# A change to a kernel

A Trainium2 kernel in Tile. Each change is traced through the code before it is run; then its result is given, and at the end why.

## The inputs

The reference program's inputs, by name, type and shape:

~~~text
x: float32 [8192, 32]
src: int32 [262144]
dst: int32 [262144]
edge_attr_32: float32 [262144, 32]
edge_attr_4: float32 [262144, 4]
edge_type_64: int32 [262144]
edge_weight: float32 [262144]
L0_gnn_weight: float32 [64, 32, 32]
L3_gnn_W1: float32 [32, 64]
L3_gnn_b1: float32 [64]
L3_gnn_W2: float32 [64, 256]
L3_gnn_b2: float32 [256]
L3_gnn_si_w0: float32 [8, 8]
L3_gnn_si_w1: float32 [8, 8]
~~~

## The kernel

This version passes the check below. Parts that the changes do not touch are left out, as marked.

~~~python
from contextlib import ExitStack
import numpy as np
import concourse.bacc as bacc
import concourse.bass as bass
import concourse.tile as tile
from concourse import mybir
from concourse._compat import with_exitstack
from concourse.bass_utils import run_bass_kernel_spmd
from concourse.masks import make_identity
FP = mybir.dt.float32
BF = mybir.dt.bfloat16
I32 = mybir.dt.int32
AF = mybir.ActivationFunctionType
OP = mybir.AluOpType
AX = mybir.AxisListType
PSUM = bass.MemoryType.PSUM
DRAM = bass.MemoryType.DRAM
P = 128
N = 8192
E = 262144
D = 32
R = 64
NB = N // P
EPS = 1e-5
ALPHA = 0.25
C110 = 1.0 / np.sqrt(3.0)
SI = 1.0 / np.sqrt(8.0)
TT = E // P
GT = 8
GG = TT // GT
WS = N // GG
WT = 32
LC = 8
NC = E // P
TG = 4
GE = TG * P
NPAD = NB * GE
NSLOT = E + NPAD
NG = NSLOT // GE
SG = 8
NSG = NG // SG
ST = SG * TG
NT = NSLOT // P
W = 40
BC = 16
CH = 64
CC = 512
NCC = P * D // CC
class Flow:
    def __init__(self, tc, engine, name):
        self.e, self.n, self.seen = engine, 0, {}
        self.sem = tc.alloc_semaphore(f"{name}_done")
    def after(self, *marks):
        for sem, n in filter(None, marks):
            if self.seen.get(id(sem), 0) < n:
                self.e.wait_ge(sem, n)
                self.seen[id(sem)] = n
        return self.e
    def mark(self, ins):
        ins.then_inc(self.sem, 1)
        self.n += 1
        self.seen_self = self.n
        return (self.sem, self.n)
class Landing:
    def __init__(self, tc, name):
        self.sem, self.n = tc.alloc_semaphore(name), 0
    def add(self, ins):
        ins.then_inc(self.sem, 16)
        self.n += 16
        return (self.sem, self.n)
    def mark(self):
        return (self.sem, self.n)
MS = 64
RG = 4
NU = N // 8
CB = 256
AW = 41200
U8 = mybir.dt.uint8
@with_exitstack
def in_order(ctx: ExitStack, tc, x, a, w0, w1, b1, w2, si, keep):
    nc = tc.nc
    dram = ctx.enter_context(tc.tile_pool(name="fdram", bufs=1, space=DRAM))
    const = ctx.enter_context(tc.tile_pool(name="fconst", bufs=1))
    pool = ctx.enter_context(tc.tile_pool(name="fps", bufs=1, space=PSUM))
    m = {}
    m["ytab"] = dram.tile([N * R, D], FP, name="fytab")
    m["xtab"] = dram.tile([N, D], FP, name="fxtab")
    m["hist"] = dram.tile([GG + 4, 8, 16], FP, name="fhist")
    m["amat"] = dram.tile([P, NU * 512], FP, name="famat")
    m["cmat"] = dram.tile([P, NU * 512], U8, name="fcmat")
    def sb(name, shape, dt=FP):
        m[name] = const.tile(shape, dt, name="f_" + name)
    sb("x_b", [P, NB, D])
    for name, dt in (("src", I32), ("row", I32), ("rel", FP)):
        sb(name, [P, TT], dt)
    sb("ident", [P, P])
    sb("shift", [P, 10 * WS])
    sb("iota_s", [P, P])
    sb("iota_b", [P, 16], BF)
    sb("stack", [P, D])
    sb("upper", [P, P])
    sb("small", [P, 8])
    sb("lnf", [P, 3, LC * D])
    sb("lns", [P, 4, LC])
    sb("arena", [P, AW])
    m["bank"] = pool.tile([P, 8, 512], FP, name="bank")
    res = keep.tile([P, NB, D], FP, name="x_a")
    m["x_a"] = res
    bad = keep.tile([1, 1], I32, name="bad")
    with tc.tile_critical():
        raw_layers(tc, x, a, w0, w1, b1, w2, si, m, bad)
    return res, bad
def raw_layers(tc, x, a, w0, w1, b1, w2, si, m, bad):
    nc = tc.nc
    PE, V, A, G, S = (Flow(tc, e, n) for e, n in ((nc.tensor, "pe"), (nc.vector, "dve"), (nc.scalar, "act"),
                                                  (nc.gpsimd, "pool"), (nc.sync, "sp")))
    bank, arena = m["bank"], m["arena"]
    x_a, x_b, src, row, rel = (m[k] for k in ("x_a", "x_b", "src", "row", "rel"))
    ident, shift, stack, small = (m[k] for k in ("ident", "shift", "stack", "small"))
    iota_s = m["iota_s"]
    ytab, xtab, hist, amat, cmat = (m[k] for k in ("ytab", "xtab", "hist", "amat", "cmat"))
    class Carve:
        def __init__(self, at=0):
            self.at = at
        def __call__(self, *shape, dt=FP, parts=P):
            n = int(np.prod(shape))
            words = n // {BF: 2, U8: 4}.get(dt, 1)
            v = arena[:parts, self.at:self.at + words]
            if dt != FP:
                v = v.bitcast(dt)
            self.at += words
            assert self.at <= AW, self.at
            if len(shape) == 2:
                v = v.rearrange("p (a b) -> p a b", b=shape[1])
            elif len(shape) == 3:
                v = v.rearrange("p (a b c) -> p a b c", b=shape[1], c=shape[2])
            elif len(shape) == 4:
                v = v.rearrange("p (a b c d) -> p a b c d", b=shape[1], c=shape[2], d=shape[3])
            return v
    def load(q, sem, dest, source):
        return Landing(tc, sem).add(q.e.dma_start(dest, source))
    def now(f):
        return (f.sem, f.n)
    def own(f, ins):
        mk = f.mark(ins)
        f.after(mk)
        return mk
    cut = Carve()
    meta_l = cut(P, 32, dt=BF)
    meta_k = cut(P, 32, dt=BF)
    meta_w = cut(P, 32)
    oh_l = cut(2, 16, P)
    oh_k = cut(2, 16, 2, 64)
    st_a = cut(2, 4, 2, 256)
    st_c = cut(2, 4, 2, 256, dt=U8)
    cut(1024)
    xg = cut(4, WT, D)
    oh = cut(4, GT, P, dt=BF)
    xp = cut(4, GT, 3, D, dt=BF)
    xr = cut(2, GT * D)
    win = cut(GG, D)
    end0 = cut.at
    cut = Carve(8192)
    rg = cut(64, MS, 3)
    rgi = rg.rearrange("p a b c -> p (a b c)").bitcast(I32).rearrange("p (a b c) -> p a b c", b=MS, c=3)
    cut = Carve(8192)
    nxt = cut(TT, dt=I32)
    base = cut(GG, GT, dt=I32)
    cut = Carve()
    oh_lo = cut(16 * GT, 16, 16, dt=BF)
    oh_hi = [cut(8 * GT, 16, 8, dt=BF)]
    dg = cut
    dg4, pre, idx, idx2 = dg(4, 64), dg(2, 64), dg(64, dt=I32), dg(64, dt=I32)
    NY = 5
    ys = cut(NY, 4, 512)
    w0_s = cut(R * D)
    xT = cut(NB // 4, P)
    oh_hi.append(cut(8 * GT, 16, 8, dt=BF))
    mask = cut(16, 16)
    c16 = cut(16, 16)
# ... lines 181 to 183 left out
    digits = x_b.rearrange("p d f -> p (d f)")
    hi_b = digits[:, 0:TT // 2].bitcast(BF)
    lo_b = digits[:, TT // 2:TT].bitcast(BF)
    iota = bank[:, 7, 0:P]
    w_ps = bank[:, 7, P:2 * P]
    x_ps = bank[:, 7, 2 * P:2 * P + GT * D]
    dsti = rel.bitcast(I32)
    x_in = load(A, "ld_xt", xT.rearrange("p j n -> p (j n)"), a["xT"])
    w_ld = Landing(tc, "ld_w0")
# ... lines 193 to 200 left out
    zm = V.mark(V.e.memset(z, 0.0))
    g2 = G.mark(G.e.iota(base, pattern=[[WS, GG], [0, GT]], base=-WS, channel_multiplier=0))
    g0 = G.mark(G.e.iota(iota_s, pattern=[[1, P]], base=0, channel_multiplier=0,
                         allow_small_or_imprecise_dtypes=True))
    own(G, G.e.memset(ident, 0.0))
    g1 = G.mark(G.e.affine_select(out=ident, in_=ident, compare_op=OP.not_equal, fill=1.0, base=0,
# ... lines 207 to 212 left out
    own(G, G.e.affine_select(out=mask, in_=mask, compare_op=OP.is_ge, fill=0.0, base=0,
                             pattern=[[0, 16], [-8, 16]], channel_multiplier=1))
    g4 = G.mark(G.e.affine_select(out=mask, in_=mask, compare_op=OP.is_ge, fill=0.0, base=7,
                                  pattern=[[0, 16], [8, 16]], channel_multiplier=-1))
    nm = G.mark(G.e.iota(node, pattern=[[1, 64]], base=0, channel_multiplier=64,
                         allow_small_or_imprecise_dtypes=True))
    eps, ok = small[:, 0:1], small[:, 2:6]
    V.e.memset(eps, EPS)
    V.e.memset(small[:, 1:2], 1.0)
    V.after(g0)
    V.e.tensor_copy(m["iota_b"], iota_s[:, 0:16])
    V.e.tensor_copy(iota, iota_s)
    V.after(g1, z0)
    V.e.tensor_copy(ids, ident)
    for q in range(4):
# ... lines 228 to 230 left out
    def beginnings():
        bf, xi = base.rearrange("p g t -> p (g t)"), x_a.rearrange("p d f -> p (d f)").bitcast(I32)
        V.after(dst_in, g2)
        own(V, V.e.tensor_tensor(bf, dsti, bf, op=OP.subtract))
        own(V, V.e.tensor_scalar(xi, bf, 15, None, op0=OP.bitwise_and))
        own(V, V.e.tensor_copy(lo_b.rearrange("p (n t g) -> p n t g", t=GT, g=16),
                               xi.rearrange("p (n g t) -> p n t g", t=GT, g=16)))
        own(V, V.e.tensor_scalar(xi, bf, 4, None, op0=OP.arith_shift_right))
        V.e.tensor_copy(hi_b.rearrange("p (n t g) -> p n t g", t=GT, g=16),
                        xi.rearrange("p (n g t) -> p n t g", t=GT, g=16))
        V.after(nxt_in)
        own(V, V.e.tensor_tensor(nxt, dsti, nxt, op=OP.is_gt))
        V.e.tensor_reduce(ok[:, 2:3], nxt, AX.X, OP.max)
        own(V, V.e.tensor_copy(rel, bf))
        for c in range(16):
            V.e.tensor_scalar(oh_lo[:, :, c, :], lo_b.rearrange("p (k g) -> p k g", g=16), float(c), None, op0=OP.is_equal)
        for h in range(2):
            n = 1024
            begun[h] = V.mark(V.e.tensor_tensor(oh_hi[h].rearrange("p k g c -> p (k g) c"),
                                                m["iota_b"][:, None, 0:8].to_broadcast([P, n, 8]),
                                                hi_b[:, n * h:n * (h + 1), None].to_broadcast([P, n, 8]), op=OP.is_equal))
        S.after(zm)
        h_ld = Landing(tc, "st_hist")
# ... lines 254 to 260 left out
        for k in range(8):
            PE.after(begun[k // 4], cm)
            for h in range(2):
                n = 2 * k + h
                for t in range(GT):
                    ins = PE.e.matmul(counts[:, h], oh_hi[n // 8][:, n % 8 * GT + t].rearrange("p g c -> p (g c)"),
                                      oh_lo[:, n * GT + t].rearrange("p c g -> p (c g)"),
# ... lines 268 to 293 left out
        vm = own(V, V.e.tensor_sub(pre[:, 1 - f, :], pre[:, f, :], deg))
# ... lines 295 to 327 left out
    def indirect(dest, table, ix):
        return G.e.indirect_dma_start(out=dest, out_offset=None, in_=table,
                                      in_offset=bass.IndirectOffsetOnAxis(ap=ix, axis=0))
# ... lines 331 to 336 left out
    for j in range(NB // 4):
        for c in range(4):
# ... lines 339 to 342 left out
            for h in range(2):
# ... lines 344 to 350 left out
                Q = A if busy or h == 0 else V
# ... lines 352 to 360 left out
    TP = 8
    g_ld = [[Landing(tc, f"gath{k}_{n}") for n in range(WT // TP)] for k in range(4)]
    LAG = 2
# ... lines 364 to 384 left out
    def normalize(l, c, acc, pm, x_in, x_out, x3=None):
# ... lines 386 to 391 left out
        vm = V.mark(V.e.tensor_sub(yc, y, lns[:, 1, :, None].to_broadcast([P, LC, D])))
        A.after(vm)
        V.after(A.mark(A.e.activation(sq, yc, AF.Square)))
        A.after(V.mark(V.e.tensor_reduce(lns[:, 2], sq, AX.X, OP.add)))
# ... lines 396 to 407 left out
        if l == 2:
            S.after(ln_last[0])
            x_st.add(S.e.dma_start(xtab.rearrange("(d p) f -> p d f", p=P)[:, ds, :], xo))
        return read
    def windows(c, acc, free):
        d0 = c * LC
# ... lines 414 to 424 left out
        for n, (j, lo, hi) in enumerate(todo):
            g0 = 4 * (d0 + lo) + j
            ins = PE.e.matmul(acc[:, lo * D:hi * D].rearrange("p (d f) -> p d f", f=D),
                              shift[:, P - WS * j:2 * P - WS * j], wv[:, g0 // 4:g0 // 4 + hi - lo, g0 % 4, :],
                              start=(n == 0), stop=(n == len(todo) - 1))
        return PE.mark(ins)
    def ready(c):
        return min(GG, 4 * (LC * (c + 1) - 1) + 5)
    def one_hot(o, t, n):
        return V.e.tensor_tensor(o, iota[:, None, :].to_broadcast([P, n, P]),
                                 rel[:, t:t + n, None].to_broadcast([P, n, P]), op=OP.is_equal)
    def slots():
        V.after(nm, begun["rec"])
        keyi, key = rgi[:, :, :, 1], rg[:, :, :, 1]
        srci, srcf = rgi[:, :, :, 0], rg[:, :, :, 0]
        hold = Carve(4096)(64, MS)
        holdi = hold.rearrange("p a b -> p (a b)").bitcast(I32).rearrange("p (a b) -> p a b", b=MS)
        own(V, V.e.tensor_copy(key, keyi))
        V.e.tensor_scalar(holdi, srci, 7, None, op0=OP.arith_shift_right)
        own(V, V.e.tensor_tensor(key, key, node[:, :, None].to_broadcast([P, 64, MS]), op=OP.subtract))
        own(V, V.e.tensor_scalar(key, key, 0.0, 1000.0, op0=OP.not_equal, op1=OP.mult))
        own(V, V.e.tensor_scalar(srci, srci, 127, None, op0=OP.bitwise_and))
        V.e.tensor_copy(srcf, srci)
        own(V, V.e.tensor_copy(hold, holdi))
        vm = V.mark(V.e.tensor_tensor(key, key, hold, op=OP.add))
        PE.after(vm)
        free = [None] * 4
        n = 0
        for f, dest in ((0, meta_l), (1, meta_k), (2, meta_w)):
            for k4 in range(8):
                b = n % 4
                n += 1
                PE.after(free[b])
                for k in range(4):
                    kp = 4 * k4 + k
                    ins = PE.e.transpose(bank[:, 3 + b, k * P:(k + 1) * P],
                                         rg[:, 2 * kp:2 * kp + 2, :, f].rearrange("p h s -> p (h s)"), ident)
                pm = PE.mark(ins)
                A.after(pm)
                free[b] = A.mark(A.e.activation(dest[:, :, 4 * k4:4 * k4 + 4].rearrange("p n k -> p k n"),
                                                bank[:, 3 + b, :].rearrange("p (k n) -> p k n", n=P), AF.Copy))
        return now(A)
    acc_free = [None]
    oh_used = [None, None]
# ... lines 469 to 471 left out
    units = [0]
    def matrices(i):
        b, pp, k0 = i % 2, i // 2, 16 * (i % 2)
        WB = 8
        if i % WB == 0:
            n = min(WB * 16, CB * 16 - i * 16)
            V.after(now(V))
            own(V, V.e.tensor_copy(w_ps[:, 0:n], meta_w.rearrange("p n k -> p (n k)")[:, i * 16:i * 16 + n]))
        V.after(oh_used[b])
        own(V, V.e.tensor_tensor(oh_k[:, b, :, 0, :], iota[:, None, 0:64].to_broadcast([P, 16, 64]),
                                 meta_k[:, pp, k0:k0 + 16, None].to_broadcast([P, 16, 64]), op=OP.is_equal))
        V.e.tensor_tensor(oh_l[:, b], iota[:, None, :].to_broadcast([P, 16, P]),
                          meta_l[:, pp, k0:k0 + 16, None].to_broadcast([P, 16, P]), op=OP.is_equal)
        wo = (i % WB) * 16
        vm = V.mark(V.e.tensor_tensor(oh_k[:, b, :, 1, :], oh_k[:, b, :, 0, :],
                                      w_ps[:, wo:wo + 16, None].to_broadcast([P, 16, 64]), op=OP.mult))
        PE.after(vm)
        for q in range(4):
            bk = [2 + (2 * units[0] + h) % 5 for h in range(2)]
            PE.after(*(bank_free[b5] for b5 in bk))
            for j in range(4):
                for h in range(2):
                    hs_ = slice(64 * h, 64 * h + 64)
                    ins = PE.e.matmul(bank[:, bk[h], P * j:P * (j + 1)],
                                      oh_l[hs_, b, 4 * q + j, :], oh_k[hs_, b, 4 * q + j].rearrange("p c s -> p (c s)"),
                                      start=True, stop=True)
            pm = PE.mark(ins)
            A.after(pm, st_ld[b].mark() if q == 0 and st_ld[b].n else None)
            for h in range(2):
                sjc = bank[:, bk[h], :].rearrange("p (j c s) -> p c s j", c=2, s=64)
                A.e.activation(st_c[:, b, q, h].rearrange("p (s j) -> p s j", j=4), sjc[:, 0], AF.Copy)
                bank_free[bk[h]] = am = A.mark(A.e.activation(st_a[:, b, q, h].rearrange("p (s j) -> p s j", j=4), sjc[:, 1], AF.Copy))
            units[0] += 1
        oh_used[b] = pm
        S.after(am)
        st_ld[b].add(S.e.dma_start(amat[:, 2048 * i:2048 * (i + 1)], st_a[:, b].rearrange("p u h c -> p (u h c)")))
        st_ld[b].add(S.e.dma_start(cmat[:, 2048 * i:2048 * (i + 1)], st_c[:, b].rearrange("p u h c -> p (u h c)")))
    NS = TT // WT
    NO = 4
    oh_free = [None] * NO
    agg_free = [freed[0], freed[0]]
    G.after(r0, *y_done)
    V.after(*y_done)
    PE.after(*freed)
    FIRST = 8
    made = 0
    done = 0
    per = 4
    AHEAD = 12
    landed = {}
    sums_of = {}
    made_at = [None]
    upper16 = -65536
    def fetch_rows(g, h, let):
        if g < GG:
            G.after(let)
            gathers(ytab, row, g * GT // WT, g * GT % WT + h * GT // 2, GT // 2)
            if h == 1:
                landed[g] = under_way[-1]
    def parts(g):
        k, t0, u = g * GT // WT % 4, g * GT % WT, g % 4
        xv = xg[:, k, t0:t0 + GT, :].rearrange("p t f -> p (t f)")
        r = xr[:, g % 2]
        pi = x_ps.bitcast(I32)
        part = [xp[:, u, :, c, :] for c in range(3)]
        tf = lambda v: v.rearrange("p (t f) -> p t f", f=D)
        V.after(landed[g], prev_parts[0])
        own(V, V.e.tensor_scalar(pi, xv.bitcast(I32), upper16, None, op0=OP.bitwise_and))
        V.e.tensor_copy(part[0], tf(x_ps))
        taken[k][g % 4] = own(V, V.e.tensor_tensor(r, xv, x_ps, op=OP.subtract))
        own(V, V.e.tensor_scalar(pi, r.bitcast(I32), upper16, None, op0=OP.bitwise_and))
        V.e.tensor_copy(part[1], tf(x_ps))
        prev_parts[0] = V.mark(V.e.tensor_tensor(part[2], tf(r), tf(x_ps), op=OP.subtract))
        return prev_parts[0]
    def bank_out(n):
        V.after(sums_of[per * n + per - 1])
        agg_free[n % 2] = vm = V.mark(V.e.tensor_reduce(
            win[:, per * n:per * (n + 1), :], bank[:, n % 2, 0:per * 3 * D].rearrange("p (g c f) -> p g f c", c=3, f=D),
            AX.X, OP.add))
        return vm
    prev_parts = [None]
    for g in range(AHEAD):
        for h in range(2):
            fetch_rows(g, h, None)
    for g in range(GG + 2):
        if g >= 2 and (g - 2) % per == per - 1:
            vm = bank_out((g - 2) // per)
            while done < NB // LC and ready(done) <= g - 1:
                acc = bank[:, (g - 2) // per % 2, 0:LC * D]
                agg_free[(g - 2) // per % 2] = vm = normalize(0, done, acc, windows(done, acc, (vm,)), x_a, x_b)
                done += 1
        if g >= GG:
            continue
        h, bk, c = g % NO, (g // per) % 2, g % per
        if g == FIRST // 2:
            V.after(slots(), x_in)
        V.after(oh_free[h])
        one_hot(oh[:, h], g * GT, GT)
        PE.after(parts(g))
        if c == 0:
            PE.after(agg_free[bk])
        for t in range(GT):
            ins = PE.e.matmul(bank[:, bk, 3 * c * D:3 * (c + 1) * D], oh[:, h, t, :],
                              xp[:, g % 4, t].rearrange("p c f -> p (c f)"), start=(t == 0), stop=(t == GT - 1))
        oh_free[h] = sums_of[g] = PE.mark(ins)
        fetch_rows(g + AHEAD, 0, sums_of[g])
        if g >= FIRST:
            upto = min(CB, (g - FIRST + 1) * CB // (GG - FIRST - 4))
            while made < upto:
                matrices(made)
# ... lines 582 to 585 left out
    cut = Carve()
    buf = [cut(16384), cut(16384)]
    x3 = cut(NB, 3 * D, dt=BF)
    sums = cut(2, 512)
    TOP = cut.at
# ... lines 591 to 602 left out
    u8 = [buf[0][:, 8192 * k:8192 * (k + 1)].bitcast(U8) for k in range(2)]
    ring = [buf[1][:, 4096 * k:4096 * (k + 1)].bitcast(BF) for k in range(4)]
    def bring(n):
        if n < len(seq):
            l, c = seq[n]
            b = n % 2
            if l == 1:
                S.after(*(last_made if n == 0 else end if n == 1 else (buf_free[b],)))
                land[n] = m_ld[b].add(S.e.dma_start(buf[b], amat[:, c * 16384:(c + 1) * 16384]))
            else:
                S.after(buf_free[0], *(cast.get(c - 2, [None])[-1] or ()))
                land[n] = c_ld[c % 2].add(S.e.dma_start(u8[c % 2], cmat[:, c * 32768:(c + 1) * 32768]))
# ... lines 615 to 630 left out
    def self_part(j):
        xv = x_b[:, 4 * j:4 * j + 4, :].rearrange("p d f -> p (d f)")
        u = j % 2
        if j == 0:
            V.after(si_in)
            own_part[0] = V.mark(V.e.tensor_scalar(sis, si_s, float(SI), None, op0=OP.mult))
        PE.after(ln_last[0], zf[u], own_part[0])
        tm = PE.mark(PE.e.transpose(bank[:, 4 + u, 0:P], xv, ident))
        A.after(tm)
        zx_in[j] = A.mark(A.e.activation(zx[:, u], bank[:, 4 + u, 0:P], AF.Copy))
    def self_rest(j):
        xv = x_b[:, 4 * j:4 * j + 4, :].rearrange("p d f -> p (d f)")
        u = j % 2
        PE.after(zx_in[j], zf[1 - u])
        V.after(PE.mark(PE.e.matmul(bank[:, 6, 0:P], zx[:, u], sis, start=True, stop=True)))
        zf[u] = V.mark(V.e.tensor_add(z[:, 4 * j:4 * j + 4, :].rearrange("p d f -> p (d f)"), bank[:, 6, 0:P], xv))
# ... lines 647 to 661 left out
    SHARE = (0, 48, 104, 128)
# ... lines 663 to 740 left out
    cut = Carve()
# ... lines 742 to 753 left out
    a1 = cut(8, 8)
    vm = cut(2, WT, 3, 8)
    MW = 344
    NP, NO = 6, 6
# ... lines 758 to 760 left out
    red = cut(2, 4, 8)
    oh = cut(NO, 4, P)
    r1 = cut(24)
    assert cut.at <= TOP
    S.after(*free)
    V.after(*free)
    c_ld = Landing(tc, "ld_c")
    for q in range(4):
        c_ld.add(S.e.dma_start(w1_s[q * D:(q + 1) * D, :], w1))
    for h in range(2):
# ... lines 771 to 777 left out
    NQ = TT // 4
    G.after(x_st.mark())
    batch = {}
    def fetch(s):
        k = s % 3
        S.after(ef_free[k], sh_free[k])
        e_in = e_ld[k].add(S.e.dma_start(ef[:, k], a["ea32"][:, 2 * s:2 * s + 2, :]))
        s_in = s_ld[k].add(S.e.dma_start(sh[:, k].rearrange("p t c -> p (t c)"),
                                         a["ea4"][:, 4 * s * WT:4 * (s + 1) * WT]))
        batch[s] = dict(e=e_in, s=s_in)
    AHEAD = 8
    rows = {}
    factor = {}
    def fetch_rows(q):
        if q < NQ:
            G.after(quad.get(q - AHEAD, {}).get("w"))
            rows[q // 2] = gathers(xtab, src, q // 8, q % 8 * 4, 4)
# ... lines 795 to 829 left out
    def w_bank():
        k = nxt[0] % 2
        nxt[0] += 1
        return k, bank[:, 3 + 2 * k:5 + 2 * k, :].rearrange("p b (h c) -> p (b h) c", c=256)
# ... lines 834 to 880 left out
        ins = None
# ... lines 882 to 937 left out
def any_order(ctx: ExitStack, tc, x, src, dst, ea32, ea4, et, ew, w0, w1, b1, w2, si, out):
    nc = tc.nc
    V, A, G, T = nc.vector, nc.scalar, nc.gpsimd, nc.tensor
    dram = ctx.enter_context(tc.tile_pool(name="dram", bufs=1, space=DRAM))
    const = ctx.enter_context(tc.tile_pool(name="const", bufs=1))
    recs = dram.tile([NSLOT, W], FP, name="recs")
    ytab = dram.tile([N * R, D], FP, name="ytab")
    xtabs = [dram.tile([N, D], FP, name=f"xtab{i}") for i in range(3)]
    parts = [dram.tile([NG, P, D], FP, name=f"parts{i}") for i in range(4)]
    ident = const.tile([P, P], FP, name="ident")
    make_identity(nc, ident)
    iota_n = const.tile([P, P], FP, name="iota_n")
    G.iota(iota_n, pattern=[[1, P]], base=0, channel_multiplier=0, allow_small_or_imprecise_dtypes=True)
    iota_p = const.tile([P, 1], FP, name="iota_p")
    G.iota(iota_p, pattern=[[0, 1]], base=0, channel_multiplier=1, allow_small_or_imprecise_dtypes=True)
    eps = const.tile([P, 1], FP, name="eps")
    V.memset(eps, EPS)
    ones_f = const.tile([P, P], FP, name="ones_f")
    V.memset(ones_f, 1.0)
    gsel = const.tile([P, 5, NB], FP, name="gsel")
    with ExitStack() as ph:
        big = ph.enter_context(tc.tile_pool(name="big", bufs=1))
        wk = ph.enter_context(tc.tile_pool(name="wk", bufs=2))
        rp = ph.enter_context(tc.tile_pool(name="rp", bufs=3))
        ps = ph.enter_context(tc.tile_pool(name="ps", bufs=1, space=PSUM))
        dst_i = big.tile([P, NC], I32, name="dst_i")
        nc.sync.dma_start(dst_i, dst.rearrange("(p c) -> p c", p=P))
        src_i = big.tile([P, NC], I32, name="src_i")
        A.dma_start(src_i, src.rearrange("(p c) -> p c", p=P))
        et_i = big.tile([P, NC], I32, name="et_i")
        A.dma_start(et_i, et.rearrange("(p c) -> p c", p=P))
        ew_s = big.tile([P, NC], FP, name="ew_s")
        nc.sync.dma_start(ew_s, ew.rearrange("(p c) -> p c", p=P))
        bk_i = big.tile([P, NC], I32, name="bk_i")
        V.tensor_scalar(bk_i, dst_i, 7, None, op0=OP.arith_shift_right)
        bk = big.tile([P, NC], BF, name="bk")
        V.tensor_copy(bk, bk_i)
        lo_i = big.tile([P, NC], I32, name="lo_i")
        V.tensor_scalar(lo_i, dst_i, 127, None, op0=OP.bitwise_and)
        cnt = big.tile([P, NB], FP, name="cnt")
        for b in range(NB):
            eq = wk.tile([P, NC], BF, name="eq")
            V.tensor_scalar(eq, bk, float(b), None, op0=OP.is_equal, op1=OP.add, accum_out=cnt[:, b:b + 1])
        upper = big.tile([P, P], FP, name="upper")
        V.tensor_scalar(upper, iota_n, iota_p, None, op0=OP.is_gt)
        upper_b = big.tile([P, P], BF, name="upper_b")
        V.tensor_copy(upper_b, upper)
        ones_b = big.tile([P, P], BF, name="ones_b")
        V.memset(ones_b, 1.0)
        def groups_of(shape, n, name):
            i = big.tile(shape, I32, name=name + "_i")
            V.tensor_scalar(i, n, float(GE - 1), None, op0=OP.add)
            j = big.tile(shape, I32, name=name + "_j")
            V.tensor_scalar(j, i, GE.bit_length() - 1, None, op0=OP.arith_shift_right)
            f = big.tile(shape, FP, name=name)
            V.tensor_copy(f, j)
            return f
        nb_ps = ps.tile([NB, P], FP, name="pa")
        T.matmul(nb_ps, cnt, ones_f, start=True, stop=True)
        pg = groups_of([NB, P], nb_ps, "pg")
        gs_ps = ps.tile([P, NB], FP, name="pa")
        T.matmul(gs_ps, pg, upper[:NB, :NB], start=True, stop=True)
        gstart = big.tile([P, NB], FP, name="gstart")
        V.tensor_copy(gstart, gs_ps)
        ge_ps = ps.tile([P, NB], FP, name="pa")
        T.matmul(ge_ps, pg, ident[:NB, :NB], start=True, stop=True)
        gend = big.tile([P, NB], FP, name="gend")
        V.tensor_add(gend, gstart, ge_ps)
        gid = big.tile([P, 5], FP, name="gid")
        G.iota(gid, pattern=[[P, 5]], base=0, channel_multiplier=1, allow_small_or_imprecise_dtypes=True)
        for c in range(5):
            lt = big.tile([P, NB], FP, name="lt")
            V.tensor_scalar(lt, gend, gid[:, c:c + 1], None, op0=OP.is_gt)
            V.scalar_tensor_tensor(gsel[:, c, :], gstart, gid[:, c:c + 1], lt, op0=OP.is_le, op1=OP.mult)
        nn_ps = ps.tile([P, 1], FP, name="pa")
        cnt2 = big.tile([P, NB, 2], FP, name="cnt2")
        V.tensor_copy(cnt2, cnt[:, :, None].to_broadcast([P, NB, 2]))
        T.matmul(nn_ps, cnt2.rearrange("p b h -> p (b h)"), ones_f[:, :1], start=True, stop=True)
        pn = big.tile([P, 2], FP, name="pn")
# ... lines 1017 to 1019 left out
        half = big.tile([P, NB, 2], FP, name="half")
        G.iota(half, pattern=[[2, NB], [0, 2]], base=0, channel_multiplier=0, allow_small_or_imprecise_dtypes=True)
        par_i = big.tile([P, 1], I32, name="par_i")
        G.iota(par_i, pattern=[[0, 1]], base=0, channel_multiplier=1)
        par_j = big.tile([P, 1], I32, name="par_j")
        V.tensor_scalar(par_j, par_i, 1, None, op0=OP.bitwise_and)
        par = big.tile([P, 1], FP, name="par")
        V.tensor_copy(par, par_j)
        even = big.tile([P, 1], FP, name="even")
        V.tensor_scalar(even, par, -1.0, 1.0, op0=OP.mult, op1=OP.add)
        m2 = big.tile([P, P], FP, name="m2")
        V.tensor_scalar(m2, half.rearrange("p b h -> p (b h)"), iota_p, even, op0=OP.is_gt, op1=OP.mult)
        pre_ps = ps.tile([P, 2], FP, name="pa")
        T.matmul(pre_ps, m2, pn, start=True, stop=True)
        pre = big.tile([P, 2], FP, name="pre")
        V.tensor_copy(pre, pre_ps)
        tot_ps = ps.tile([P, 1], FP, name="pa")
        T.matmul(tot_ps, even.to_broadcast([P, P]), pn[:, 0:1], start=True, stop=True)
        sc = big.tile([P, 8], FP, name="sc")
# ... lines 1039 to 1041 left out
        bix = big.tile([P, 1], FP, name="bix")
# ... lines 1043 to 1045 left out
        V.tensor_scalar(s_(4), s_(3), float(GE), s_(2), op0=OP.mult, op1=OP.add)
# ... lines 1047 to 1049 left out
        jv = big.tile([P, half_ge], FP, name="jv")
        G.iota(jv, pattern=[[1, half_ge]], base=0, channel_multiplier=0, allow_small_or_imprecise_dtypes=True)
        V.tensor_scalar(s_(7), par, float(half_ge), None, op0=OP.mult)
        jw = big.tile([P, half_ge], FP, name="jw")
        V.tensor_scalar(jw, jv, s_(7), None, op0=OP.add)
        used = big.tile([P, half_ge], FP, name="used")
        V.tensor_scalar(used, jw, s_(1), s_(6), op0=OP.is_lt, op1=OP.mult)
        ppos = big.tile([P, half_ge], I32, name="ppos")
        V.scalar_tensor_tensor(ppos, jw, s_(5), used, op0=OP.add, op1=OP.add)
        prec = big.tile([P, W], FP, name="prec")
        V.memset(prec, 0.0)
        V.memset(prec[:, 2:3], float(P))
        def scatter(pos, rec):
            st = G.indirect_dma_start(
                out=recs[:, :], out_offset=bass.IndirectOffsetOnAxis(ap=pos, axis=0), in_=rec, in_offset=None)
            tc.declare_no_dep(st.ins, group="recs", reason="each edge has a row of its own")
            tc.add_to_no_dep_group("recs", st.ins)
        iota_b = big.tile([P, NB, BC], BF, name="iota_b")
        G.iota(iota_b, pattern=[[1, NB], [0, BC]], base=0, channel_multiplier=0, allow_small_or_imprecise_dtypes=True)
        before = big.tile([P, BC, BC], BF, name="before")
        V.tensor_tensor(before, iota_n[:, :BC, None].to_broadcast([P, BC, BC]),
                        iota_n[:, None, :BC].to_broadcast([P, BC, BC]), op=OP.is_gt)
        w0_s = big.tile([D, R * D], FP, name="w0_s")
        nc.sync.dma_start(w0_s, w0)
        x_t = big.tile([P, NB, D], FP, name="x_t")
        A.dma_start(x_t, x.rearrange("(j p) d -> p j d", p=P))
        def table(j):
            tp = ps.tile([D, P], FP, name="pt")
            T.transpose(tp, x_t[:, j, :], ident)
            xT = wk.tile([D, P], FP, name="xT")
            A.activation(xT, tp, AF.Copy)
            yp = ps.tile([P, R * D], FP, name="py")
            for k in range(4):
                T.matmul(yp[:, k * 512:(k + 1) * 512], xT, w0_s[:, k * 512:(k + 1) * 512], start=True, stop=True)
            ys = wk.tile([P, R * D], FP, name="ys")
            A.activation(ys, yp, AF.Copy)
            nc.sync.dma_start(ytab[j * P * R:(j + 1) * P * R, :].rearrange("(p r) d -> p (r d)", p=P), ys)
        run = wk.tile([P, NB], FP, name="run")
        V.tensor_scalar(run, gstart, float(GE), None, op0=OP.mult)
        ea32_v = ea32.rearrange("(p c) d -> p c d", p=P)
        ea4_v = ea4.rearrange("(p c) d -> p c d", p=P)
        for ch in range(NC // CH):
            cs = slice(ch * CH, (ch + 1) * CH)
            e32 = rp.tile([P, CH, D], FP, name="e32", bufs=2)
            nc.sync.dma_start(e32, ea32_v[:, cs, :])
            e4 = rp.tile([P, CH, 4], FP, name="e4", bufs=2)
            A.dma_start(e4, ea4_v[:, cs, :])
            rec = rp.tile([P, CH, W], FP, name="rec")
# ... lines 1098 to 1105 left out
            pw = wk.tile([P, nk, BC, BC], BF, name="pw")
# ... lines 1107 to 1111 left out
            pos = wk.tile([P, nk, BC], FP, name="pos")
            V.tensor_reduce(pos, pw, AX.X, OP.add)
            sel = wk.tile([P, nk, BC], FP, name="sel")
            for k in range(nk):
                oh = wk.tile([P, NB, BC], BF, name="oh")
                V.tensor_tensor(oh, iota_b, bkc[:, k, None, :].to_broadcast([P, NB, BC]), op=OP.is_equal)
                s = wk.tile([P, NB], BF, name="s")
                with nc.allow_low_precision(reason="whole numbers up to 16"):
                    V.tensor_reduce(s, oh, AX.X, OP.add)
                pp = ps.tile([P, 2, NB], FP, name="pp", bufs=2)
                T.matmul(pp[:, 0], upper_b, s, start=True, stop=True)
                T.matmul(pp[:, 1], ones_b, s, start=True, stop=True)
                base = wk.tile([P, NB], FP, name="base")
                V.tensor_add(base, run, pp[:, 0])
                nrun = wk.tile([P, NB], FP, name="run")
                V.tensor_add(nrun, run, pp[:, 1])
                run = nrun
                pr = wk.tile([P, NB, BC], FP, name="pr")
                V.tensor_tensor(pr, oh, base[:, :, None].to_broadcast([P, NB, BC]), op=OP.mult)
                V.tensor_reduce(sel[:, k], pr.rearrange("p b c -> p c b"), AX.X, OP.add)
            posi = wk.tile([P, CH], I32, name="posi", bufs=3)
# ... lines 1133 to 1139 left out
    keep = ctx.enter_context(tc.tile_pool(name="keep", bufs=1))
    meta = keep.tile([P, NT, 4], FP, name="meta")
    xa = keep.tile([NB, P * D], FP, name="xa")
    xb = keep.tile([NB, P * D], FP, name="xb")
    nc.sync.dma_start(xa, x.rearrange("(b n) d -> b (n d)", b=NB))
    recs_v = recs.rearrange("(g p t) w -> p g (t w)", p=P, t=TG)
    def gather(dest, table, idx):
        G.indirect_dma_start(out=dest, out_offset=None, in_=table,
                             in_offset=bass.IndirectOffsetOnAxis(ap=idx, axis=0))
    def layer(l, table, x_in, x_out):
        with ExitStack() as ph:
            sb = ph.enter_context(tc.tile_pool(name=f"sb{l}", bufs=2))
            pst = ph.enter_context(tc.tile_pool(name=f"ps{l}", bufs=1, space=PSUM))
            if l == 3:
                w1_s = sb.tile([P, TG, 64], FP, name="w1_s", bufs=1)
# ... lines 1155 to 1157 left out
                b1_s = sb.tile([64, 1], FP, name="b1_s", bufs=1)
                nc.sync.dma_start(b1_s, b1)
                w2_s = sb.tile([65, 256], FP, name="w2_s", bufs=1)
                nc.sync.dma_start(w2_s, w2)
                hts = []
                for k in range(3):
                    h = sb.tile([65, TG, P], FP, name=f"h{k}", bufs=1)
                    V.memset(h[64:65], 1.0)
                    hts.append(h)
            for g in range(NSG):
                ts = slice(g * ST, (g + 1) * ST)
                gs = slice(g * SG, (g + 1) * SG)
                if l in (0, 3):
                    rc = sb.tile([P, ST, W], FP, name="rc", bufs=3)
# ... lines 1172 to 1174 left out
                idx = sb.tile([P, ST], I32, name="idx", bufs=3)
                V.tensor_copy(idx, meta[:, ts, 1 if l == 0 else 0])
                xg = sb.tile([P, ST, D], FP, name="xg", bufs=3)
                for t in range(ST):
                    gather(xg[:, t, :], table[:, :], idx[:, t:t + 1])
                if l == 1:
                    msg = sb.tile([P, ST, D], FP, name="msg")
# ... lines 1182 to 1186 left out
                agg = pst.tile([P, SG, D], FP, name="agg", bufs=2)
                for q in range(SG):
                    oh = sb.tile([P, TG, P], FP, name="oh", bufs=4)
# ... lines 1190 to 1194 left out
                ag = sb.tile([P, SG, D], FP, name="ag")
                A.activation(ag, agg, AF.Copy)
                A.dma_start(parts[l][gs].rearrange("g n d -> n g d"), ag)
        with ExitStack() as ph:
            sb = ph.enter_context(tc.tile_pool(name=f"ln{l}", bufs=2))
            pst = ph.enter_context(tc.tile_pool(name=f"lnps{l}", bufs=2, space=PSUM))
            pv = parts[l].rearrange("g n d -> g (n d)")
            if l == 3:
                si_s = sb.tile([P, P], FP, name="si_s", bufs=1)
# ... lines 1204 to 1206 left out
                sis = sb.tile([P, P], FP, name="sis", bufs=1)
                V.tensor_scalar(sis, si_s, float(SI), None, op0=OP.mult)
            for c in range(NCC):
                cs = slice(c * CC, (c + 1) * CC)
                nn = CC // D
                pt = sb.tile([P, 5, CC], FP, name="pt")
                nc.sync.dma_start(pt[:, 0:4, :], pv[0:4 * P, cs].rearrange("(a p) f -> p a f", p=P))
                A.dma_start(pt[0:NG - 4 * P, 4, :], pv[4 * P:, cs])
                acc = pst.tile([NB, CC], FP, name="acc")
# ... lines 1216 to 1218 left out
                y = sb.tile([NB, nn, D], FP, name="y")
                yf = y.rearrange("b n d -> b (n d)")
                V.tensor_add(yf, acc, x_in[:, cs])
                if l == 3:
                    xt_p = pst.tile([P, 4, NB], FP, name="xt_p")
                    for q in range(4):
                        T.transpose(xt_p[:, q, :], x_in[:, c * CC + q * P:c * CC + (q + 1) * P], ident[:NB, :NB])
                    xt = sb.tile([P, 4, NB], FP, name="xt")
                    A.activation(xt, xt_p, AF.Copy)
                    sip = pst.tile([NB, CC], FP, name="sip")
# ... lines 1229 to 1231 left out
                st = sb.tile([NB, 4, nn], FP, name="st")
                V.tensor_reduce(st[:, 0], y, AX.X, OP.add)
                V.tensor_scalar(st[:, 1], st[:, 0], 1.0 / D, None, op0=OP.mult)
                yc = sb.tile([NB, nn, D], FP, name="yc")
                V.tensor_sub(yc, y, st[:, 1, :, None].to_broadcast([NB, nn, D]))
                sq = sb.tile([NB, nn, D], FP, name="sq")
                A.activation(sq, yc, AF.Square)
                V.tensor_reduce(st[:, 2], sq, AX.X, OP.add)
                sd = sb.tile([NB, nn], FP, name="sd")
# ... lines 1241 to 1246 left out
    def edge_products(sb, pst, g, rc, xg, w1_s, b1_s, w2_s, hts):
        sh = sb.tile([P, ST, 4], FP, name="sh")
        V.tensor_scalar(sh, rc[:, :, 4:8], ALPHA, None, op0=OP.mult)
        shc = sb.tile([P, ST, 3], FP, name="shc")
        V.tensor_scalar(shc, rc[:, :, 5:8], float(ALPHA * C110), None, op0=OP.mult)
        v = xg[:, :, 8:].rearrange("p t (i m) -> p t i m", m=3)
        a0 = sb.tile([P, ST, 16], FP, name="a0")
        V.tensor_tensor(a0[:, :, 0:8], xg[:, :, 0:8], sh[:, :, 0:1].to_broadcast([P, ST, 8]), op=OP.mult)
        vs = sb.tile([P, ST, 8, 3], FP, name="vs")
        V.tensor_tensor(vs, v, shc[:, :, None, :].to_broadcast([P, ST, 8, 3]), op=OP.mult)
        V.tensor_reduce(a0[:, :, 8:16], vs, AX.X, OP.add)
        vm = sb.tile([P, ST, 3, 8], FP, name="vm")
        V.tensor_tensor(vm.rearrange("p t m i -> p t (m i)").rearrange("p t (m i) -> p t i m", i=8), v,
                        sh[:, :, None, 0:1].to_broadcast([P, ST, 8, 3]), op=OP.mult)
        msg = sb.tile([P, ST, D], FP, name="msg")
        red = sb.tile([P, ST, 4, 8], FP, name="red")
        ea = sb.tile([P, ST * D], FP, name="ea")
        A.activation(ea.rearrange("p (t f) -> p t f", f=D), rc[:, :, 8:], AF.Copy)
        for q in range(SG):
            qs = slice(q * TG, (q + 1) * TG)
            ef_p = pst.tile([P, P], FP, name="ef_p")
            T.transpose(ef_p, ea[:, q * P:(q + 1) * P], ident)
            ef = sb.tile([P, P], FP, name="ef")
            A.activation(ef, ef_p, AF.Copy)
            h_p = pst.tile([64, TG, P], FP, name="h_p")
# ... lines 1272 to 1275 left out
            w_p = pst.tile([P, TG, 256], FP, name="w_p", bufs=2)
            for t in range(TG):
                T.matmul(w_p[:, t, :], h[:, t, :], w2_s, start=True, stop=True)
            p0 = sb.tile([P, TG, 8, 16], FP, name="p0")
# ... lines 1280 to 1282 left out
            p1 = sb.tile([P, TG, 4, 64], FP, name="p1")
# ... lines 1284 to 1291 left out
        tm = sb.tile([P, ST, 8, 3], FP, name="tm")
# ... lines 1293 to 1302 left out
def gnn_kernel(ctx: ExitStack, tc, x, src, dst, ea32, ea4, et, ew, w0, w1, b1, w2, si, laid, out):
    nc = tc.nc
    keep = ctx.enter_context(tc.tile_pool(name="result", bufs=1))
    res, bad = in_order(tc, x, laid, w0, w1, b1, w2, si, keep)
    n_bad = nc.values_load(bad[0:1, 0:1], min_val=0, max_val=P)
    with tc.If(n_bad == 0) as fits:
        nc.sync.dma_start(out.rearrange("(d p) f -> p d f", p=P), res)
    with fits.Else():
        any_order(tc, x, src, dst, ea32, ea4, et, ew, w0, w1, b1, w2, si, out)
def kernel(**inputs):
# ... lines 1313 to 1332 left out
    rec = np.concatenate([rec, np.tile(np.array([0, N, 0], np.int32), (MS, 1))]).view(np.float32).reshape(-1, RG * 3)
# ... lines 1334 to 1339 left out
    args = [nc.dram_tensor(k, v.shape, mybir.dt.from_np(v.dtype), kind="ExternalInput").ap()
            for k, v in arrays.items()]
    more = {k[5:]: nc.dram_tensor(k, v.shape, mybir.dt.from_np(v.dtype), kind="ExternalInput").ap()
            for k, v in laid.items()}
    out = nc.dram_tensor("out_x", (N, D), FP, kind="ExternalOutput").ap()
# ... lines 1345 to 1349 left out
~~~

## The check

Each version is built for the chip and then run in the instruction-level simulator with its race detector on. The run must end, and the outputs must be finite and agree with the reference within bounds. A version can fail by a data race, a semaphore race, a deadlock, NaN or inf, wrong values, a read of memory that it has not written, or a refusal by the build. The simulator fills memory that was never written with NaN and refuses most reads of bytes that still belong to an earlier tile. Tile gives a tile its slot at its first write; tiles of one tag take their slots in the order in which the code first writes them, while other ready work may be reordered; a deadlock over slots is found when the kernel is built. The race detector takes semaphore waits and drains, with what follows from them, as order. Queue order serves between TensorE's matmuls and transposes, except in the row-tile case below; on another engine it does not order a compute instruction's write after an earlier compute instruction's read, whatever the distance. It also counts as data races, when nothing orders them, two engines on one PSUM bank and 32-partition quadrant, reads included; two matmuls from different row tiles of one tiling mode into one bank and quadrant; and two Pool instructions in which different Q7 cores both read or both write the same 16 partitions, the cores being counted from each operand's start partition. A wait on an engine's compute instruction covers its earlier compute instructions. Most reads of SBUF or PSUM bytes last written under another tensor's name are refused, padding included.

## Change 1, to the kernel above

~~~diff
--- before.py
+++ after.py
@@ -74,6 +74,7 @@
 RG = 4
 NU = N // 8
 CB = 256
+WB = 8
 AW = 41200
 U8 = mybir.dt.uint8
 @with_exitstack
@@ -97,6 +98,7 @@
     sb("shift", [P, 10 * WS])
     sb("iota_s", [P, P])
     sb("iota_b", [P, 16], BF)
+    sb("pair", [P, P, 2], BF)
     sb("stack", [P, D])
     sb("upper", [P, P])
     sb("small", [P, 8])
@@ -149,16 +151,19 @@
     meta_l = cut(P, 32, dt=BF)
     meta_k = cut(P, 32, dt=BF)
     meta_w = cut(P, 32)
-    oh_l = cut(2, 16, P)
-    oh_k = cut(2, 16, 2, 64)
+    oh_l = cut(2, 8, P, 2, dt=BF)
+    oh_k = cut(2, 8, 4 * 64, 2, dt=BF).rearrange("p b k (w s) r -> p b k w s r", s=64)
     st_a = cut(2, 4, 2, 256)
     st_c = cut(2, 4, 2, 256, dt=U8)
-    cut(1024)
+    cut(2048)
+    w_p = cut(3, WB * 16, dt=BF)
+    w_r = cut(2, WB * 16)
     xg = cut(4, WT, D)
-    oh = cut(4, GT, P, dt=BF)
+    oh = cut(4, GT // 2, P, 2, dt=BF)
     xp = cut(4, GT, 3, D, dt=BF)
     xr = cut(2, GT * D)
     win = cut(GG, D)
+    rel_b = cut(TT, dt=BF)
     end0 = cut.at
     cut = Carve(8192)
     rg = cut(64, MS, 3)
@@ -185,7 +190,9 @@
     hi_b = digits[:, 0:TT // 2].bitcast(BF)
     lo_b = digits[:, TT // 2:TT].bitcast(BF)
     iota = bank[:, 7, 0:P]
-    w_ps = bank[:, 7, P:2 * P]
+    iota2 = bank[:, 7, 0:P].bitcast(BF).rearrange("p (c r) -> p c r", r=2)
+    w_ps = [bank[:, 7, P:2 * P], bank[:, 0, 384:384 + WB * 8]]
+    wv_ = [w_ps[0].bitcast(BF)[:, 0:P], w_ps[0].bitcast(BF)[:, P:2 * P], w_ps[1].bitcast(BF)]
     x_ps = bank[:, 7, 2 * P:2 * P + GT * D]
     dsti = rel.bitcast(I32)
     x_in = load(A, "ld_xt", xT.rearrange("p j n -> p (j n)"), a["xT"])
@@ -221,7 +228,9 @@
     V.e.memset(small[:, 1:2], 1.0)
     V.after(g0)
     V.e.tensor_copy(m["iota_b"], iota_s[:, 0:16])
-    V.e.tensor_copy(iota, iota_s)
+    pair = m["pair"]
+    own(V, V.e.tensor_copy(pair, iota_s[:, :, None].to_broadcast([P, P, 2])))
+    V.e.tensor_copy(iota, pair.rearrange("p c r -> p (c r)").bitcast(FP))
     V.after(g1, z0)
     V.e.tensor_copy(ids, ident)
     for q in range(4):
@@ -430,6 +439,11 @@
         return PE.mark(ins)
     def ready(c):
         return min(GG, 4 * (LC * (c + 1) - 1) + 5)
+    def pairs(o, c, v):
+        n = v.shape[-1] // 2
+        return V.e.tensor_tensor(o, iota2[:, None, 0:c].to_broadcast([P, n, c, 2]),
+                                 v.rearrange("p (n r) -> p n r", r=2)[:, :, None, :].to_broadcast([P, n, c, 2]),
+                                 op=OP.is_equal)
     def one_hot(o, t, n):
         return V.e.tensor_tensor(o, iota[:, None, :].to_broadcast([P, n, P]),
                                  rel[:, t:t + n, None].to_broadcast([P, n, P]), op=OP.is_equal)
@@ -472,19 +486,28 @@
     units = [0]
     def matrices(i):
         b, pp, k0 = i % 2, i // 2, 16 * (i % 2)
-        WB = 8
         if i % WB == 0:
-            n = min(WB * 16, CB * 16 - i * 16)
+            n = WB * 16
+            w = meta_w.rearrange("p n k -> p (n k)")[:, i * 16:i * 16 + n]
+            r, up = w_r[:, 0, 0:n], w_r[:, 1, 0:n]
+            ri, upi = r.bitcast(I32), up.bitcast(I32)
             V.after(now(V))
-            own(V, V.e.tensor_copy(w_ps[:, 0:n], meta_w.rearrange("p n k -> p (n k)")[:, i * 16:i * 16 + n]))
+            own(V, V.e.tensor_scalar(upi, w.bitcast(I32), upper16, None, op0=OP.bitwise_and))
+            V.e.tensor_copy(w_p[:, 0], up)
+            own(V, V.e.tensor_tensor(r, w, up, op=OP.subtract))
+            own(V, V.e.tensor_scalar(upi, ri, upper16, None, op0=OP.bitwise_and))
+            V.e.tensor_copy(w_p[:, 1], up)
+            own(V, V.e.tensor_tensor(w_p[:, 2], r, up, op=OP.subtract))
+            wi = w_p.rearrange("p c n -> p (c n)").bitcast(I32)
+            V.e.tensor_scalar(w_ps[0].bitcast(I32), wi[:, 0:n], -1, None, op0=OP.bitwise_and)
+            own(V, V.e.tensor_scalar(w_ps[1].bitcast(I32), wi[:, n:n + n // 2], -1, None, op0=OP.bitwise_and))
         V.after(oh_used[b])
-        own(V, V.e.tensor_tensor(oh_k[:, b, :, 0, :], iota[:, None, 0:64].to_broadcast([P, 16, 64]),
-                                 meta_k[:, pp, k0:k0 + 16, None].to_broadcast([P, 16, 64]), op=OP.is_equal))
-        V.e.tensor_tensor(oh_l[:, b], iota[:, None, :].to_broadcast([P, 16, P]),
-                          meta_l[:, pp, k0:k0 + 16, None].to_broadcast([P, 16, P]), op=OP.is_equal)
+        own(V, pairs(oh_k[:, b, :, 0], 64, meta_k[:, pp, k0:k0 + 16]))
+        pairs(oh_l[:, b], P, meta_l[:, pp, k0:k0 + 16])
         wo = (i % WB) * 16
-        vm = V.mark(V.e.tensor_tensor(oh_k[:, b, :, 1, :], oh_k[:, b, :, 0, :],
-                                      w_ps[:, wo:wo + 16, None].to_broadcast([P, 16, 64]), op=OP.mult))
+        for c in range(3):
+            wc = wv_[c][:, wo:wo + 16].rearrange("p (n r) -> p n r", r=2)[:, :, None, :].to_broadcast([P, 8, 64, 2])
+            vm = V.mark(V.e.tensor_tensor(oh_k[:, b, :, 1 + c], oh_k[:, b, :, 0], wc, op=OP.mult))
         PE.after(vm)
         for q in range(4):
             bk = [2 + (2 * units[0] + h) % 5 for h in range(2)]
@@ -492,9 +515,12 @@
             for j in range(4):
                 for h in range(2):
                     hs_ = slice(64 * h, 64 * h + 64)
-                    ins = PE.e.matmul(bank[:, bk[h], P * j:P * (j + 1)],
-                                      oh_l[hs_, b, 4 * q + j, :], oh_k[hs_, b, 4 * q + j].rearrange("p c s -> p (c s)"),
-                                      start=True, stop=True)
+                    k8, k2 = (4 * q + j) // 2, (4 * q + j) % 2
+                    o = bank[:, bk[h], P * j:P * (j + 1)]
+                    PE.e.matmul(o, oh_l[hs_, b, k8, :, k2], oh_k[hs_, b, k8, 0:2, :, k2].rearrange("p w s -> p (w s)"),
+                                start=True, stop=False)
+                    PE.e.matmul(o[:, 64:P], oh_l[hs_, b, k8, :, k2], oh_k[hs_, b, k8, 2, :, k2], start=False, stop=False)
+                    ins = PE.e.matmul(o[:, 64:P], oh_l[hs_, b, k8, :, k2], oh_k[hs_, b, k8, 3, :, k2], start=False, stop=True)
             pm = PE.mark(ins)
             A.after(pm, st_ld[b].mark() if q == 0 and st_ld[b].n else None)
             for h in range(2):
@@ -512,6 +538,7 @@
     agg_free = [freed[0], freed[0]]
     G.after(r0, *y_done)
     V.after(*y_done)
+    own(V, V.e.tensor_copy(rel_b, rel))
     PE.after(*freed)
     FIRST = 8
     made = 0
@@ -566,12 +593,12 @@
         if g == FIRST // 2:
             V.after(slots(), x_in)
         V.after(oh_free[h])
-        one_hot(oh[:, h], g * GT, GT)
+        pairs(oh[:, h], P, rel_b[:, g * GT:(g + 1) * GT])
         PE.after(parts(g))
         if c == 0:
             PE.after(agg_free[bk])
         for t in range(GT):
-            ins = PE.e.matmul(bank[:, bk, 3 * c * D:3 * (c + 1) * D], oh[:, h, t, :],
+            ins = PE.e.matmul(bank[:, bk, 3 * c * D:3 * (c + 1) * D], oh[:, h, t // 2, :, t % 2],
                               xp[:, g % 4, t].rearrange("p c f -> p (c f)"), start=(t == 0), stop=(t == GT - 1))
         oh_free[h] = sums_of[g] = PE.mark(ins)
         fetch_rows(g + AHEAD, 0, sums_of[g])
@@ -764,6 +791,7 @@
     assert cut.at <= TOP
     S.after(*free)
     V.after(*free)
+    own(V, V.e.tensor_copy(iota, iota_s))
     c_ld = Landing(tc, "ld_c")
     for q in range(4):
         c_ld.add(S.e.dma_start(w1_s[q * D:(q + 1) * D, :], w1))
~~~

### Trace

1. Hunks in the diff's order.
   - Global `WB = 8`.
   - New SBUF tile `pair`, [P, P, 2] bf16.
   - Carve changes: `oh_l` and `oh_k` become bf16 in pairs, the pad goes from 1024 to 2048 words, `w_p`, `w_r` and `rel_b` are new, and `oh` is reshaped.
   - PSUM views: `iota2` over bank 7 columns 0:128. `w_ps` becomes a list: bank 7 columns 128:256 and bank 0 columns 384:448.
   - `iota` is filled from `pair`.
   - Helper `pairs` is new.
   - `matrices` splits the weights into three bf16 parts, stores them in both `w_ps` pieces, makes the one-hots by `pairs`, and does three multiplies.
   - Its matmuls become three per (j, h), accumulating.
   - `rel_b` is copied from `rel` after `y_done`.
   - The group loop uses `pairs` and the new indexing of `oh`.
   - Before the final stage `iota` is rewritten from `iota_s`.

2. Arena space, in words. `meta_l` 2048, `meta_k` 2048 and `meta_w` 4096 give 8192. `oh_l` is 2·8·128·2/2 = 2048, giving 10240. `oh_k` is 2·8·256·2/2 = 4096, giving 14336. `st_a` gives 18432, `st_c` 19456, the pad 21504, `w_p` (192) 21696, `w_r` (256) 21952, `xg` 26048, `oh` 28096, `xp` 29632, `xr` 30144, `win` 38336 and `rel_b` 39360. `assert self.at <= AW` holds with AW = 41200. `rg` runs from 8192 to 20480, so it stays inside the scratch area and the pad, below `w_p`.

3. SBUF total per partition, in bytes. `x_b` and `x_a` take 16384; `src`, `row` and `rel` 24576; `ident`, `iota_s` and `upper` 1536; `shift` 1280; `iota_b` 32; `pair` 512; `stack` 128; `small` 32; `lnf` 3072; `lns` 128; the arena 164800; `bad` about 32. The sum is 212512. The Trainium skill's SBUF page gives about 208 KiB usable. It fits by about 300 bytes on the printed tiles.

4. Does `iota2` hold the right values? `pair[p, c, r] = c` in bf16, exact to 127. The copy to `iota` is fp32 to fp32 over 128 words, each holding the bf16 value twice. `own(V, ...)` waits for the write of `pair` before that copy. The PSUM write is 4-byte, as required; the later bf16 reads of PSUM are legal. These bit patterns are 0 or ordinary normals, so the values come through.

5. Do the operands of `pairs` agree? For `oh_l[:, b]` the output is [P, 8, 128, 2], `iota2[:, None, 0:128]` is broadcast to the same shape, and the 16 metadata values become [P, 8, 1, 2], also broadcast. One input is in PSUM, one in SBUF. For `oh` with GT = 8, n is 4 and the output [P, 4, 128, 2]. Edge t sits at `[t // 2, :, t % 2]`, which the matmul reads. Slot k of `matrices` is read at `k8 = (4 * q + j) // 2`, `k2 = (4 * q + j) % 2`. These agree.

6. Weight split. `w_p[:, 0]` holds the high 16 bits of w, `w_p[:, 1]` those of the remainder, and `w_p[:, 2]` the rest in bf16. The dependent steps carry `own`, including the last one before `wi` is read, and that wait on V's count also covers the preceding unmarked copies. `wi[:, 0:128]` fills the 128 words of `w_ps[0]`; `wi[:, 128:192]` fills 64 words of `w_ps[1]`. As bf16 these are 256 and 128 elements, matching the three entries of `wv_`. The stores are int32, so the write width is legal.

7. Accumulation in `matrices`. The first matmul, with `start=True`, writes 128 columns of `o`; two more add to columns 64:128. No other group opens in that bank between them; h = 0 and h = 1 take different banks (`2 + (2u + h) % 5`). At j = 1 the start clears bits in the bank, but the j = 0 sum is already complete. That closes.

8. `rel_b` occupies words 38336 to 39360, inside the earlier `oh_hi[1]` (35328 to 39424). The histogram matmuls that read `oh_hi[1]` are issued among those of the row tables, and the copy follows `V.after(*y_done)`. Some of that chain is left out, so the point is left open and carries no weight.

9. Bank 0 now has a second user. `w_ps[1]` is `bank[:, 0, 384:448]`. The group sums go to `bank[:, bk, 3 * c * D:3 * (c + 1) * D]` with `bk = (g // per) % 2`; at c = 3 they end at column 384. Columns are disjoint, but when bk = 0 the bank is shared. Is every V access to `w_ps[1]` ordered against those matmuls?

10. First trip: GG = 256, FIRST = 8. At g = 8, `bk = 2 % 2 = 0` and c = 0. V issues `pairs(oh[:, 0], ...)` and then `parts(8)`. PE waits on the mark of `parts(8)` and on `agg_free[0]`, then runs eight matmuls into bank 0, columns 0:96, all 128 partitions. V has no wait on them. `upto = min(256, 1 * 256 // 244) = 1`, so `matrices(0)` runs in the same trip.

11. In `matrices(0)`, `i % WB == 0`. V does `V.after(now(V))`, a wait on its own counter only, and the split's `own` steps wait on V only. It then writes `w_ps[1].bitcast(I32)` in bank 0. `V.after(oh_used[0])` comes later and is None. So between the mark that releases PE and this write, V waits on nothing from PE. The latest PE wait it could hold is from an earlier slot (`oh_free[0]`, the sums of g = 4) or the transposes behind `slots()`; neither covers the matmuls of g = 8.

12. In the other direction, PE's wait for g = 8 ends at `parts(8)`, before V's write to bank 0. `PE.after(vm)` inside `matrices` stands behind the g = 8 matmuls in PE's queue, so it orders later PE work only. The pair is unordered both ways.

13. A middle trip: on further groups with bk = 0, such as g = 9 to 11 and 16 to 19, every `matrices` call reads `wv_[2]` from bank 0 in the c = 2 multiply while group matmuls may write that bank. `agg_free` orders the bank's reuse against `bank_out` and `normalize` only, not against these reads.

14. Could disjoint columns save it? The PSUM page of the Trainium skill says a TensorE write and a VectorE read or write in one bank and quadrant collide even at disjoint columns. The check counts that as a race. The old `w_ps` lay wholly in bank 7, where the printed uses during this loop (`iota`, `x_ps`) are VectorE accesses, so the conflict is new.

15. Remaining place: the rewrite of `iota` before the final stage is V-only in bank 7, after `V.after(*free)`, and has its own wait. No finding there.

16. Weighing: space, shapes, dtypes and values close on the printed lines. The third weight part in bank 0 is met at g = 8 in the first `matrices` call, and no semaphore stands between it and the g = 8 group matmuls on any schedule. The forecast is a data race by PSUM bank conflict.

Verdict before the run: it fails with a data race (chance of passing: 4 in 100).

### Result

The version failed with a data race.

~~~text
PsumBankConflict: PSUM bank conflict (core 0): DVE WRITE(bank_86) and the earlier PE WRITE(bank_86) both use PSUM bank 0, partitions 0-31, and nothing orders them: the earlier instruction is PE instruction #554 and engine DVE is only synchronized with PE instructions through #522.
Prior Instruction I-2417 :  PE Matmult out=[dt.float32@bank_86_set:[[4096, 128], [1, 96]]] in=[dt.bfloat16@f_arena_85_set+56864:[[82400, 128], [1, 96]], dt.bfloat16@f_arena_85_set+52865:[[82400, 128], [2, 128]]] start_tensor_calc=False stop_tensor_calc=True tile_size=(128, 128) tile_position=(0, 0)  update:S[pe_done]++1
Current Instruction I-2445 : DVE TensorScalarPtr out=[dt.int32@bank_86_set+384:[[4096, 128], [1, 64]]] in=[dt.int32@f_arena_85_set+21632:[[41200, 128], [1, 64]], -1] op0=AluOpType.bitwise_and reverse0=False op1=AluOpType.bypass reverse1=False apply_transpose=False is_tensor_scalar_addr=False is_scalar_tensor_tensor=False is_tensor_tensor_scan=False negate_second_output=False  update:S[dve_done]++1
~~~

## Trying a fix

Step 11 already found this fault: the DVE write at `bank_86_set+384` is `w_ps[1]` in `matrices(0)`, and PE instruction #554 is a group matmul into columns 0:96, while DVE has waited through #522 only. The repair must also remove the reads of `wv_[2]` from bank 0; `w_p[:, 2]` already holds that part.

~~~diff
--- before.py
+++ after.py
@@ -192,6 +192,6 @@
     iota = bank[:, 7, 0:P]
     iota2 = bank[:, 7, 0:P].bitcast(BF).rearrange("p (c r) -> p c r", r=2)
-    w_ps = [bank[:, 7, P:2 * P], bank[:, 0, 384:384 + WB * 8]]
-    wv_ = [w_ps[0].bitcast(BF)[:, 0:P], w_ps[0].bitcast(BF)[:, P:2 * P], w_ps[1].bitcast(BF)]
+    w_ps = bank[:, 7, P:2 * P]
+    wv_ = [w_ps.bitcast(BF)[:, 0:P], w_ps.bitcast(BF)[:, P:2 * P], w_p[:, 2]]
     x_ps = bank[:, 7, 2 * P:2 * P + GT * D]
     dsti = rel.bitcast(I32)
@@ -500,6 +500,5 @@
             own(V, V.e.tensor_tensor(w_p[:, 2], r, up, op=OP.subtract))
             wi = w_p.rearrange("p c n -> p (c n)").bitcast(I32)
-            V.e.tensor_scalar(w_ps[0].bitcast(I32), wi[:, 0:n], -1, None, op0=OP.bitwise_and)
-            own(V, V.e.tensor_scalar(w_ps[1].bitcast(I32), wi[:, n:n + n // 2], -1, None, op0=OP.bitwise_and))
+            own(V, V.e.tensor_scalar(w_ps.bitcast(I32), wi[:, 0:n], -1, None, op0=OP.bitwise_and))
         V.after(oh_used[b])
         own(V, pairs(oh_k[:, b, :, 0], 64, meta_k[:, pp, k0:k0 + 16]))
~~~

The weights leave bank 0: two parts fill the 128 words in bank 7, and the third is read from SBUF after its `own` wait. `V.after(now(V))` orders the next rewrite of `w_p` after the last multiply. No space is added. The main remaining risk is `st_a`, now at words 14336 to 18432: its first half lies under `buf[0]`, whose first load waits on the left-out `last_made`. Chance of passing: 77 in 100.

The patched version passed the check.

The run confirms that the race in bank 0 is gone and that the feared overlap of `st_a` with `buf[0]` raised nothing; the patched version was not run on a chip. The patch cures the fault and adds no wait. It gives up the PSUM copy of the third weight part: the c = 2 multiply now reads two SBUF inputs. No other printed place needs mending.

## Why change 1 failed

The deciding rule comes from the check: two engines on one PSUM bank and quadrant need an order, disjoint columns included. Before the change the whole of `w_ps` lay in bank 7, away from the group sums.

A run on the chip could be harmed, if the two accesses overlap in time: the Trainium skill's PSUM page says such overlap raises PSUM_COLLISION, measured for this pairing on one host only, and that a colliding VectorE write is mostly dropped.

The trace in hindsight. Steps 9 to 12 decided it.

Step 13 is false in "`agg_free` orders the bank's reuse against `bank_out` and `normalize` only, not against these reads": a `bank_out` mark on V also covers every earlier V read, as does the mark of `parts`. What stays unordered is a read against matmuls that PE was already released to run. That second fault, the c = 2 multiply reading bank 0, is real by the code, not reported by the message, and absent from the patched version, where `wv_[2]` is in SBUF.

Recounted sums hold: arena 39360 words, 212512 bytes. Step 8 was left open on unprinted lines; the patched version keeps `rel_b` inside the old `oh_hi[1]`, and the check finds no race there. Step 15 leaned on the unprinted `free`.

To carry over. When a change places VectorE scratch in spare columns of a PSUM bank that TensorE also writes, list every matmul into that bank and the same 32-partition quadrant, and look for an order in one direction or the other, by one wait or by a chain of them, for each VectorE access; disjoint columns do not help, and the same holds for any two engines.
